# A change to a kernel

A Trainium2 kernel in raw Bass. Each change is traced through the code before it is run; then its result is given, and at the end why.

## The inputs

From the reference program:

~~~python
kernel_name = 'mk_decoder_preln_d1_seqx_r4_a8ff14'
~~~

The reference program's inputs, by name, type and shape:

~~~text
x: float32 [8, 512, 256]
ctx_1024: float32 [8, 512, 256]
L0_attn_Wqkv: float32 [256, 768]
L0_attn_bqkv: float32 [768]
L0_attn_Wln: float32 [256, 256]
L0_attn_bln: float32 [256]
L0_xattn_Wq: float32 [1024, 256]
L0_xattn_bq: float32 [1024]
L0_xattn_Wk: float32 [1024, 256]
L0_xattn_bk: float32 [1024]
L0_xattn_Wv: float32 [1024, 256]
L0_xattn_bv: float32 [1024]
L0_xattn_Wo: float32 [256, 1024]
L0_xattn_bo: float32 [256]
L0_ffn_router_w: float32 [256, 16]
L0_ffn_router_b: float32 [16]
L0_ffn_w1: float32 [16, 256, 512]
L0_ffn_b1: float32 [16, 512]
L0_ffn_w2: float32 [16, 512, 256]
L0_ffn_b2: float32 [16, 256]
~~~

## The kernel

This version passes the check below. Parts that the changes do not touch are left out, as marked.

~~~python
from contextlib import ExitStack
import numpy as np
import concourse.bass as bass
from concourse import mybir
F32 = mybir.dt.float32
F32R = mybir.dt.float32r
BF16 = mybir.dt.bfloat16
I32 = mybir.dt.int32
ACT = mybir.ActivationFunctionType
ALU = mybir.AluOpType
AX = mybir.AxisListType
P = 128
B, S, D = 8, 512, 256
# ... lines 14 to 17 left out
PAIRS = H // 2
E, TOPK, FF = 16, 4, 512
FC = FF // P
TOKENS = B * S
ALL_TILES = TOKENS // P
ROWS = 256
RT = ROWS // P
REGION = TOKENS + ROWS
MOE_TILES = (TOKENS * TOPK + E * (ROWS - 1)) // ROWS
WE = KC * FF
# ... lines 28 to 33 stand in the diff
    def __init__(self, nc, stack, name, events, step=1):
        self.sem = stack.enter_context(nc.semaphore(name))
        self.order = list(events)
        self.value = {event: (i + 1) * step for i, event in enumerate(self.order)}
        self.given = 0
    def of(self, event):
        assert self.order[self.given] == event, (self.sem, self.order[self.given], event)
        self.given += 1
        return self.sem
class Waits:
    def __init__(self, engine):
        self.engine, self.passed = engine, {}
    def wait_ge(self, signal, event, when=True):
        if when and self.passed.get(id(signal), 0) < signal.value[event]:
            self.engine.wait_ge(signal.sem, signal.value[event])
            self.passed[id(signal)] = signal.value[event]
class Phase:
    def __init__(self, nc, stack, sems, name):
        self.nc, self.stack, self.sems, self.name = nc, stack, sems, name
    def sb(self, name, shape, dtype=F32):
        return self.stack.enter_context(self.nc.sbuf_tensor(f"{self.name}_{name}", shape, dtype))
    def bank(self, name):
        return self.stack.enter_context(self.nc.psum_tensor(f"{self.name}_{name}", [P, 512], F32))
    def counts(self, name, events):
        return Signal(self.nc, self.sems, f"{self.name}_{name}", events)
    def landed(self, name, events):
        return Signal(self.nc, self.sems, f"{self.name}_{name}", events, 16)
# ... lines 61 to 67 left out
def over_tiles(row, tiles):
    return row.rearrange("p (a c) -> p a c", a=1).broadcast_to([P, tiles, row.shape[1]])
def over_columns(ap, n):
    return ap.rearrange("p (t a) -> p t a", a=1).broadcast_to([P, ap.shape[1], n])
def first_attention(nc, sems, d, x1_dram, W):
    with ExitStack() as stack:
        p = Phase(nc, stack, sems, "a1")
        sb, signal, landed = p.sb, p.counts, p.landed
# ... lines 76 to 82 left out
        rstd, power = sb("ln_rstd", [P, N_TILES]), sb("ln_power", [P, N_TILES])
# ... lines 84 to 110 left out
        tiles = [(b, t) for b in batches for t in range(N_TILES)]
        blocks = [(b, c) for b in batches for c in range(KC)]
        const = signal("const", ["zero", "ident"])
        ones_set = signal("ones_set", ["power", "ones", "half"])
        stage_in, stage_hi = landed("stage_in", ["wqkv", "wln"]), signal("stage_hi", ["wqkv", "wln"])
        stage_lo = signal("stage_lo", ["wqkv", "wln"])
        bias_in = landed("bias_in", ["bqkv", "bvT", "bln"])
        x_loaded = [landed(f"x_loaded{i}", batches[i::2]) for i in range(2)]
# ... lines 119 to 121 left out
        qk_pe, qk_ev = signal("qk_pe", tiles), signal("qk_ev", tiles)
        v_pe, v_ev, v_hi, v_lo = (signal(n, halves) for n in ("v_pe", "v_ev", "v_hi", "v_lo"))
        qk_st, qk_ag, qk_nm, s2_var, s2_inv = (signal(n, halves) for n in ("qk_st", "qk_ag", "qk_nm", "s2_var", "s2_inv"))
        squared = signal("squared", [(b, t, part) for b, t in tiles for part in ("q", "q4", "k")])
# ... lines 126 to 149 left out
        def sync(sp):
            w = Waits(sp)
            for step, at in plan:
                if step == "find_mean":
# ... lines 154 to 156 left out
                    sp.dma_start(x_in[b % 2][:], d['x'][b].rearrange("(t p) c -> p t c", p=P)
                                 ).then_inc(x_loaded[b % 2].of(b), 16)
# ... lines 159 to 342 left out
        def vector(dve):
# ... lines 344 to 348 left out
            for step, at in plan:
                if step == "find_mean":
                    b = at
                    x = x_in[b % 2]
                    w.wait_ge(x_loaded[b % 2], b)
# ... lines 354 to 362 left out
                    dve.tensor_scalar(rstd[:], mv[:, :, 1], LN_EPS, None, ALU.add).then_inc(x_var.of(b), 1)
# ... lines 364 to 383 left out
                elif step == "project":
# ... lines 385 to 387 left out
                    for t in (2 * u, 2 * u + 1):
# ... lines 389 to 391 left out
                        if t % 2 == 1:
                            w.wait_ge(v_pe, (b, u))
                            w.wait_ge(v_lo, (b - 1, 1), b >= 1)
                            dve.tensor_tensor(v32[:, t - 1:t + 1, :], V[:].rearrange("p (a c) -> p a c", a=2),
                                              over_tiles(bqkv[:, 512:768], 2), op=ALU.add).then_inc(v_ev.of((b, u)), 1)
# ... lines 397 to 401 left out
                elif step == "spread":
# ... lines 403 to 412 left out
                    dve.tensor_scalar(neg_mean[:, js], qk_mv[:, js, 0], -1.0, None, ALU.mult).then_inc(qk_nm.of((b, u)), 1)
# ... lines 414 to 419 left out
                elif step == "scale":
# ... lines 421 to 431 left out
                    dve.tensor_tensor(s4[:, ts], s4[:, ts], aq, op=ALU.mult).then_inc(s4_a.of((b, u)), 1)
# ... lines 433 to 439 left out
                    dve.tensor_tensor(qf[:, ts], s4[:, ts], aq, op=ALU.mult).then_inc(qf_ev.of((b, u)), 1)
# ... lines 441 to 449 left out
                elif step == "state":
# ... lines 451 to 467 left out
                    for c in range(KC):
                        i = dve.tensor_scalar(kv32[:, c, :], KV[:, c * D:(c + 1) * D], knorm[:, c:c + 1], None, ALU.mult)
# ... lines 470 to 472 left out
                elif step == "chunk":
                    name, _ = chunks[at]
                    if name == "WqT":
                        w.wait_ge(chunk_loaded, at)
                        dve.tensor_scalar(chunk_in, chunk_in, HD ** -0.5, None, ALU.mult
                                          ).then_inc(chunk_scaled.of(at), 1)
                elif step == "attend":
                    b = at
                    w.wait_ge(y_pe, (b - 1, 1), b >= 1)
                    for m_ in range(KC):
                        w.wait_ge(yT_hi, (b, m_))
                        dve.scalar_tensor_tensor(yT[1][:, m_, :], QK[m_][:], bvT[:, m_:m_ + 1], f32(yT[0][:, m_, :]),
                                                 op0=ALU.add, op1=sub).then_inc(yT_lo.of((b, m_)), 1)
                elif step == "output":
# ... lines 487 to 489 left out
                    for u, bank in enumerate((Y, V)):
                        ts = slice(2 * u, 2 * u + 2)
                        w.wait_ge(y_pe, (b, u))
                        dve.tensor_tensor(x1[b % 2][:, ts, :], bank[:].rearrange("p (a c) -> p a c", a=2),
                                          xb[b % 3][:, ts, :], op=ALU.add).then_inc(y_ev.of((b, u)), 1)
        def gpsimd(pool):
# ... lines 496 to 498 left out
            pool.affine_select(out=ident[:], in_=ident[:], compare_op=ALU.not_equal, fill=1.0, base=0,
                               pattern=[[-1, P]], channel_multiplier=1).then_inc(const.of("ident"), 1)
            pool.memset(power[:], -0.5).then_inc(ones_set.of("power"), 1)
            pool.memset(ones[:], 1.0).then_inc(ones_set.of("ones"), 1)
            pool.memset(half[:], 0.5).then_inc(ones_set.of("half"), 1)
            for step, at in plan:
                if step == "find_mean":
# ... lines 506 to 508 left out
                    pool.tensor_tensor(rstd[:], rstd[:], power[:], op=ALU.pow).then_inc(x_rstd.of(b), 1)
                elif step == "residual":
                    b = at
                    w.wait_ge(x_loaded[b % 2], b)
                    w.wait_ge(bias_in, "bln")
                    w.wait_ge(y_ev, (b - 3, 1), b >= 3)
                    pool.tensor_tensor(xb[b % 3][:], x_in[b % 2][:], over_tiles(bln[:], N_TILES), op=ALU.add
# ... lines 516 to 528 left out
                elif step == "scale":
# ... lines 530 to 533 left out
                    pool.tensor_tensor(k4[:, ts, :], k2[:, ts, :], k2[:, ts, :], op=ALU.mult).then_inc(k4_ev.of((b, u)), 1)
# ... lines 535 to 549 left out
SCORE_AT = {3: 0, 2: 512, 0: 896, 1: 1024}
# ... lines 551 to 558 left out
BANK_TILES = ((0,), (1, 3), (2,))
ROUTE = ("logits", "top", "shift")
CHOOSE = ("sum", "inv", "prob", "top8", "guard", "marked", "mask", "mask16", "kept", "kept_sum", "kept_inv", "weight",
# ... lines 562 to 568 stand in the diff
    plan += [("transpose_x", (0, 0)), ("transpose_x", (0, 1)), ("project_q", 0)]
    for hh in range(B * H + 2):
        b, h = divmod(hh, H)
        first, second = [], []
        if hh < B * H:
# ... lines 574 to 592 left out
            for i, place in enumerate((1, 4, 7, 10, 13)):
                for later, step in enumerate(("fetch_w2", "split_w2", "store_w2")):
# ... lines 595 to 613 left out
    return plan + [("load_w2", 1), ("output", (b, 0)), ("output", (b, 1)), ("find3", b), ("norm3", b),
                   ("transpose_x3", (b, 0)), ("transpose_x3", (b, 1)), ("route", b), ("choose", b), ("place", b),
                   ("tables", None), ("turn_gates", b), ("add_b2", (b, 0)), ("add_b2", (b, 1))]
def cross_attention(nc, sems, spent, d, x1_dram, out, rows_dram, w2_dram, routing, W, projecting, hold):
    with ExitStack() as stack:
        p = Phase(nc, stack, sems, "xa")
        sb, signal, landed = p.sb, p.counts, p.landed
# ... lines 621 to 629 left out
        rw, rb = sb("rw", [P, KC, E]), sb("rb", [P, E])
        identb, maskb = sb("identb", [P, P], BF16), sb("maskb", [P, P], BF16)
        tri, onesb = sb("tri", [P, P], BF16), sb("onesb", [P, P], BF16)
# ... lines 633 to 638 stand in the diff
                          (("stats", [P, N_TILES, 6]), ("mv", [P, N_TILES, 2]), ("rstd", [P, N_TILES]))) for n in (2, 3)}
        x1 = [cols(f"x1_{i}") for i in range(2)]
        xT = [tuple(upper(f"xT{i}{j}", [P, KC, S]) for j in range(2)) for i in range(2)]
# ... lines 642 to 652 left out
        pads = x1[0][:].rearrange("p t c -> p (t c)")[:, 0:RT * PAY].rearrange("p (a c) -> p a c", c=PAY)
        w2_raw, w2_split = sb("w2_raw", [P, FF]), sb("w2_split", [P, 2, FF], F32R)
        parts2 = list(range(2 * E))
        gates, gatesT = sb("gates", [P, N_TILES, P], F32R), sb("gatesT", [P, S], F32R)
        b2, b2_hi, b2s = xn3[:, 0, 0:D], gatesT[:, 0:D], sb("b2s", [P, D], F32R)
        rows_i = [sb(f"rows{i}", [P, N_TILES, TOPK], I32) for i in range(2)]
# ... lines 659 to 666 left out
        W2 = [hold("w2_hi")]
        heads.close()
# ... lines 669 to 675 stand in the diff
        batches, every = list(range(B)), list(range(B * H))
        blocks = [(b, c) for b in batches for c in range(KC)]
        pairs = list(range(B * PAIRS))
        parts = [(n, j) for n in pairs for j in range(2)]
# ... lines 680 to 686 stand in the diff
        b2_in, b2_ready = landed("b2_in", range(len(GATE_AT))), signal("b2_ready", ["cast", "hi", "lo"])
        x1_in = [landed(f"x1_in{i}", batches[i::2]) for i in range(2)]
        ctx_in, c_hi = landed("ctx_in", batches), signal("c_hi", batches)
# ... lines 690 to 695 left out
        stacked = [landed(f"stacked{i}", [(n, j) for n, j in parts if n % 2 == i]) for i in range(2)]
# ... lines 697 to 705 left out
        x2_out = landed("x2_out", batches)
        id_set = signal("id_set", batches)
        w2_in, w2_out = landed("w2_in", parts2), landed("w2_out", parts2)
# ... lines 709 to 711 left out
        r_dve = signal("r_dve", [(b, n) for b in batches for n in ROUTE + CHOOSE + PLACE] + list(TABLES))
        r_act, r_rows = signal("r_act", batches), signal("r_rows", batches)
        scattered = landed("scattered", [(b, t, k) for b in batches for t in range(N_TILES) for k in range(TOPK)])
        padded = landed("padded", range(E))
        last_scatter = (N_TILES - 1, TOPK - 1)
        bank_of, turn = {}, 0
        freed_by = []
        for step, at in plan:
# ... lines 720 to 726 stand in the diff
                turn += 1
        def bank(step, at):
            return work[bank_of[step, at] % 3]
        def sync(sp):
            w = Waits(sp)
            for step, at in plan:
# ... lines 733 to 770 left out
                elif step == "tables":
                    w.wait_ge(r_dve, "pad")
                    w.wait_ge(pad_set, "id")
                    for e_ in range(E):
                        row = sp.value_load(pad_i[0:1, e_:e_ + 1], min_val=0, max_val=E * REGION - ROWS)
                        sp.dma_start(rows_dram[bass.ds(row, ROWS), :].rearrange("(p a) c -> p a c", p=P), pads
# ... lines 777 to 780 left out
        def tensor(pe):
# ... lines 782 to 788 left out
            for step, at in plan:
                if step == "transpose_x":
                    b, c = at
                    w.wait_ge(ln[2]["norm"], b)
                    PJ = work_bank(step, at)
                    for t in range(N_TILES):
                        m = pe.transpose(PJ[:, t * P:(t + 1) * P], xn[:, t, c * P:(c + 1) * P], ident[:])
                    m.then_inc(x_pe.of(at), 1)
                elif step in ("project_k", "project_q"):
# ... lines 798 to 807 left out
                    PJ = work_bank(step, at)
                    for c in range(KC):
                        for i, (ww, xx) in enumerate(split3(weights, src)):
                            m = pe.matmul(PJ[:], ww[:, c, pr * P:(pr + 1) * P], xx[:, c, :],
                                          start=(c == 0 and i == 0), stop=(c == KC - 1 and i == 2))
                    m.then_inc(projected.of(n), 1)
                elif step == "project_v":
# ... lines 815 to 818 left out
                    PJ = work_bank(step, at)
                    for c in range(KC):
                        for i, (xx, ww) in enumerate(split3(cT[b % 2], W["WvT"])):
                            m = pe.matmul(PJ[:], xx[:, c, t * P:(t + 1) * P], ww[:, c, half * 512:half * 512 + 512],
# ... lines 823 to 840 left out
                elif step == "transpose_probs":
                    hh = at
                    w.wait_ge(s_norm, hh)
                    PJ = work_bank(step, at)
                    for k, target in enumerate((TB[0], TB[1], PJ)):
# ... lines 846 to 864 left out
                elif step == "output":
# ... lines 866 to 868 left out
                    PJ = work_bank(step, at)
                    for t in (2 * u, 2 * u + 1):
                        for pr in range(PAIRS):
                            m = pe.matmul(PJ[:, (t % 2) * D:(t % 2 + 1) * D], oT[:, pr, t * P:(t + 1) * P], WoT[:, pr, :],
                                          start=(pr == 0), stop=(pr == PAIRS - 1))
                    m.then_inc(out_pe.of(at), 1)
                elif step == "transpose_x3":
                    b, c = at
                    w.wait_ge(ln[3]["norm"], b)
                    PJ = work_bank(step, at)
                    for t in range(N_TILES):
                        m = pe.transpose(PJ[:, t * P:(t + 1) * P], xn3[:, t, c * P:(c + 1) * P], ident[:])
                    m.then_inc(x3_pe.of(at), 1)
                elif step == "route":
                    b = at
                    w.wait_ge(x3_ev, (b, KC - 1))
                    PJ = work_bank(step, at)
                    for t in range(N_TILES):
                        for c in range(KC):
                            m = pe.matmul(PJ[:, t * E:(t + 1) * E], xn3T[:, c, t * P:(t + 1) * P], rw[:, c, :],
                                          start=(c == 0), stop=(c == KC - 1))
                    m.then_inc(lg_pe.of(b), 1)
                elif step == "place":
                    b = at
                    w.wait_ge(r_dve, (b, "mask16"))
                    PJ = work_bank(step, at)
                    for t in range(N_TILES + 1):
                        terms = [(tri, t)] if t < N_TILES else []
                        terms += [(onesb, s_) for s_ in range(min(t, N_TILES))]
                        for i, (ww, s_) in enumerate(terms):
                            m = pe.matmul(PJ[:, t * E:(t + 1) * E], ww[:], maskb16[:, s_, :], start=(i == 0),
                                          stop=(i == len(terms) - 1))
                    m.then_inc(pos_pe.of(b), 1)
                elif step == "turn_gates":
                    b = at
                    w.wait_ge(r_dve, (b, "gate_lo"))
                    PJ = work_bank(step, at)
                    for t in range(N_TILES):
                        m = pe.transpose(PJ[:, t * P:(t + 1) * P], f32(gates[:, t, :]), ident[:])
                    m.then_inc(gates_pe.of(b), 1)
                elif step == "add_b2":
# ... lines 910 to 912 left out
                    PJ = work_bank(step, at)
                    for t in (2 * u, 2 * u + 1):
                        m = pe.matmul(PJ[:, (t % 2) * D:(t % 2 + 1) * D], gatesT[:, t * P:(t + 1) * P], b2s[:],
                                      start=True, stop=True)
                    m.then_inc(b2_pe.of(at), 1)
# ... lines 918 to 924 stand in the diff
            w = Waits(act)
            act.dma_start(WoT[:], d['WoT'].rearrange("(k p) n -> p k n", p=P)).then_inc(bias_in.of("WoT"), 16)
            act.dma_start(bqT[:], d['bq'].rearrange("(k p) -> p k", p=P), allow_slow_non_contiguous=True
# ... lines 928 to 935 left out
            w.wait_ge(const_p, "b2")
            for i, at in enumerate(GATE_AT):
                act.dma_start(b2[at:at + E], d['b2']).then_inc(b2_in.of(i), 16)
            for step, at in plan:
# ... lines 940 to 949 left out
                elif step in ("project_k", "project_q"):
                    n = at
                    PJ, pr = bank(step, at), n % PAIRS
# ... lines 953 to 955 left out
                    for j in range(2):
                        mine = slice(HD * j, HD * j + HD)
                        if step == "project_k":
                            act.activation(ks[n % 2][j][mine, 0, :], PJ[mine, :], ACT.Identity, bias=bkT[mine, pr:pr + 1]
                                           ).then_inc(k_hi.of((n, j)), 1)
                        else:
                            act.activation(qs[n % 2][j][mine, :], PJ[mine, :], ACT.Identity, bias=bqT[mine, pr:pr + 1]
# ... lines 963 to 996 left out
                elif step == "choose":
                    b = at
                    w.wait_ge(r_dve, (b, "shift"))
                    w.wait_ge(const_p, "count")
# ... lines 1001 to 1011 left out
        def vector(dve):
            w = Waits(dve)
            def stats_of(n, b, x):
# ... lines 1015 to 1024 left out
                dve.tensor_scalar(rstd[:], mv[:, :, 1], LN_EPS, None, ALU.add).then_inc(ln[n]["var"].of(b), 1)
# ... lines 1026 to 1032 left out
            for step, at in plan:
# ... lines 1034 to 1037 left out
                elif step == "find2":
# ... lines 1039 to 1041 left out
                    if b == 0:
                        w.wait_ge(bias_in, "rb")
                        dve.tensor_scalar(bqT[:], bqT[:], HD ** -0.5, None, ALU.mult).then_inc(bias_ready.of("bqT"), 1)
                        lo_rows = slice(GATE_AT[2], P)
                        w.wait_ge(b2_in, len(GATE_AT) - 1)
                        dve.tensor_copy(b2_hi, b2).then_inc(b2_ready.of("cast"), 1)
                        w.wait_ge(b2_ready, "cast")
                        dve.tensor_copy(b2s[0:GATE_AT[2], :], b2[0:GATE_AT[2]]).then_inc(b2_ready.of("hi"), 1)
# ... lines 1050 to 1062 left out
                elif step in ("project_k", "project_q"):
                    n = at
                    PJ, pr = bank(step, at), n % PAIRS
# ... lines 1066 to 1090 left out
                elif step == "normalise":
# ... lines 1092 to 1095 left out
                    for i in range(N_TILES):
                        row = prob[hh % 2][:, SCORE_AT[i]:SCORE_AT[i] + (i + 1) * P]
# ... lines 1098 to 1105 left out
                elif step == "output":
# ... lines 1107 to 1112 left out
                    dve.tensor_tensor(x2[:, ts, :], bank(step, at)[:].rearrange("p (a c) -> p a c", a=2),
                                      x1[b % 2][:, ts, :], op=ALU.add).then_inc(x2_ev.of(at), 1)
# ... lines 1115 to 1122 left out
                elif step == "route":
# ... lines 1124 to 1126 left out
                    dve.tensor_tensor(lg[:], bank(step, at)[:, 0:N_TILES * E].rearrange("p (t e) -> p t e", t=N_TILES),
                                      over_tiles(rb[:], N_TILES), op=ALU.add).then_inc(r_dve.of((b, "logits")), 1)
# ... lines 1129 to 1133 left out
                elif step == "choose":
# ... lines 1135 to 1138 left out
                    dve.tensor_reduce(red[:], pr, AX.X, ALU.add).then_inc(r_dve.of((b, "sum")), 1)
# ... lines 1140 to 1142 left out
                    dve.tensor_tensor(pr, pr, over_columns(red[:], E), op=ALU.mult).then_inc(r_dve.of((b, "prob")), 1)
# ... lines 1144 to 1158 left out
                    dve.tensor_tensor(pr, pr, mask[:], op=ALU.mult).then_inc(r_dve.of((b, "kept")), 1)
                    w.wait_ge(r_dve, (b, "kept"))
                    dve.tensor_reduce(red[:], pr, AX.X, ALU.add).then_inc(r_dve.of((b, "kept_sum")), 1)
# ... lines 1162 to 1164 left out
                    dve.tensor_tensor(gate, pr, over_columns(red[:], E), op=ALU.mult).then_inc(r_dve.of((b, "weight")), 1)
                    w.wait_ge(r_dve, (b, "weight"))
                    w.wait_ge(const_p, "gates")
                    w.wait_ge(gates_pe, b - 1, b >= 1)
                    hi, lo, again = (gates[:, :, at_:at_ + E] for at_ in GATE_AT)
# ... lines 1170 to 1177 left out
                elif step == "add_b2":
# ... lines 1179 to 1182 left out
                    dve.tensor_tensor(x2[:, ts, :], bank(step, at)[:].rearrange("p (a c) -> p a c", a=2), x2[:, ts, :],
                                      op=ALU.add).then_inc(b2_ev.of(at), 1)
                elif step == "place":
                    b = at
                    PJ = bank(step, at)
                    w.wait_ge(pos_pe, b)
                    w.wait_ge(const_p, "count")
                    w.wait_ge(r_dve, (b - 1, "count"), b >= 1)
                    dve.tensor_tensor(pos[:], PJ[:, 0:N_TILES * E].rearrange("p (t e) -> p t e", t=N_TILES),
                                      over_tiles(count[:], N_TILES), op=ALU.add).then_inc(r_dve.of((b, "pos")), 1)
                    w.wait_ge(r_dve, (b, "pos"))
                    dve.tensor_tensor(count[:], PJ[:, N_TILES * E:(N_TILES + 1) * E], count[:], op=ALU.add
                                      ).then_inc(r_dve.of((b, "count")), 1)
                    dve.tensor_tensor(key[:], pos[:], over_tiles(ebase[:], N_TILES), op=ALU.add
                                      ).then_inc(r_dve.of((b, "key")), 1)
                    w.wait_ge(r_dve, (b, "key"))
                    dve.tensor_tensor(key[:], key[:], mask[:], op=ALU.mult).then_inc(r_dve.of((b, "key_masked")), 1)
# ... lines 1200 to 1203 left out
                    w.wait_ge(r_dve, (b, "key8"))
                    w.wait_ge(scattered, (b - 2, *last_scatter), b >= 2)
# ... lines 1206 to 1212 stand in the diff
                    dve.memset(one, 1.0).then_inc(r_dve.of("one"), 1)
                    dve.tensor_scalar(scr_i[:], count[:], float(ROWS - 1), None, ALU.add).then_inc(r_dve.of("tiles_up"), 1)
# ... lines 1215 to 1218 left out
                    dve.tensor_copy(tiles, scr_i[:]).then_inc(r_dve.of("tiles"), 1)
                    w.wait_ge(r_dve, "tiles")
                    dve.tensor_tensor_scan(cum, one, tiles, 0.0, ALU.mult, ALU.add).then_inc(r_dve.of("cum"), 1)
                    w.wait_ge(r_dve, "cum")
                    dve.tensor_scalar(hit, cum, number[:, 0:1], None, ALU.is_le).then_inc(r_dve.of("hit"), 1)
                    w.wait_ge(r_dve, "hit")
                    dve.tensor_reduce(owner, hit, AX.X, ALU.add).then_inc(r_dve.of("owner"), 1)
                    w.wait_ge(r_dve, "owner")
                    dve.tensor_tensor(hit, hit, tiles, op=ALU.mult).then_inc(r_dve.of("hit_tiles"), 1)
                    w.wait_ge(r_dve, "hit_tiles")
                    dve.tensor_reduce(before, hit, AX.X, ALU.add).then_inc(r_dve.of("before"), 1)
                    dve.tensor_scalar(some, owner, float(E), None, ALU.is_lt).then_inc(r_dve.of("some"), 1)
                    w.wait_ge(r_dve, "some")
# ... lines 1232 to 1237 stand in the diff
                                             ).then_inc(r_dve.of("row_at"), 1)
                    w.wait_ge(r_dve, "row_at")
                    dve.tensor_tensor(row, row, count[:, 0:1], op=ALU.subtract).then_inc(r_dve.of("row_past"), 1)
                    w.wait_ge(r_dve, "row_past")
                    dve.scalar_tensor_tensor(row, row, some, count[:, 0:1], op0=ALU.mult, op1=ALU.add
                                             ).then_inc(r_dve.of("row_some"), 1)
                    PJ = bank(step, at)
# ... lines 1245 to 1250 stand in the diff
            w.wait_ge(const, "zero")
            pool.affine_select(out=ident[:], in_=ident[:], compare_op=ALU.not_equal, fill=1.0, base=0,
                               pattern=[[-1, P]], channel_multiplier=1).then_inc(const.of("ident"), 1)
# ... lines 1254 to 1257 left out
            pool.affine_select(out=identb[:], in_=identb[:], compare_op=ALU.not_equal, fill=1.0, base=0,
                               pattern=[[-1, P]], channel_multiplier=1).then_inc(mask_set.of("identb"), 1)
            pool.affine_select(out=maskb[:], in_=maskb[:], compare_op=ALU.is_ge, fill=NEG, base=0,
                               pattern=[[-1, P]], channel_multiplier=1).then_inc(mask_set.of("maskb"), 1)
            pool.affine_select(out=tri[:], in_=tri[:], compare_op=ALU.is_ge, fill=0.0, base=-1,
                               pattern=[[1, P]], channel_multiplier=-1).then_inc(mask_set.of("tri"), 1)
            for e_ in range(E):
                i = pool.memset(ebase[:, e_:e_ + 1], float(e_ * REGION + 1))
            i.then_inc(const_p.of("ebase"), 1)
            pool.iota(number[:], [[0, 1]], base=0, channel_multiplier=1, allow_small_or_imprecise_dtypes=True
                      ).then_inc(const_p.of("number"), 1)
            pool.iota(region[:], [[REGION, E]], base=0, channel_multiplier=0, allow_small_or_imprecise_dtypes=True
                      ).then_inc(const_p.of("region"), 1)
            for i_ in range(4):
                pool.memset(probs[:, :, E + i_:E + i_ + 1], float(-1 - i_))
                i = pool.memset(sentinel[:, :, i_:i_ + 1], float(-1 - i_))
            i.then_inc(const_p.of("guards"), 1)
            pool.memset(count[:], 0.0).then_inc(const_p.of("count"), 1)
# ... lines 1276 to 1281 stand in the diff
                    hi, lo = cT[b % 2]
                    w.wait_ge(c_hi, b)
                    w.wait_ge(k_pe, (b - 2) * PAIRS + PAIRS - 1, b >= 2)
                    pool.tensor_tensor(lo[:], ctx32[:], f32(hi[:]), op=ALU.subtract).then_inc(c_lo.of(b), 1)
                elif step in ("find2", "find3"):
                    n, b = int(step[-1]), at
                    w.wait_ge(ln[n]["var"], b)
                    pool.tensor_tensor(norms[n][2][:], norms[n][2][:], power[:], op=ALU.pow
                                       ).then_inc(ln[n]["rstd"].of(b), 1)
                elif step == "norm2":
# ... lines 1292 to 1294 left out
                    pool.tensor_tensor(x1[b % 2][:], x1[b % 2][:], over_tiles(bo[:], N_TILES), op=ALU.add
                                       ).then_inc(x1_bias.of(b), 1)
                elif step == "output" and at == (B - 1, 0):
# ... lines 1298 to 1300 left out
                    pool.iota(pads[:, :, ID:ID + 1].bitcast(I32), [[1, RT]], base=TOKENS, channel_multiplier=RT
                              ).then_inc(pad_set.of("id"), 1)
                elif step == "place":
                    b = at
                    w.wait_ge(scattered, (b - 1, *last_scatter), b >= 1)
                    pool.iota(xn3[:, :, ID:ID + 1].bitcast(I32), [[P, N_TILES]], base=b * S, channel_multiplier=1
# ... lines 1307 to 1318 left out
        with nc.Block() as block:
            block.tensor(tensor)
            block.scalar(scalar)
# ... lines 1322 to 1328 stand in the diff
        sb, signal, landed = p.sb, p.counts, p.landed
        (W2_hi, w2_hi_in), (W2_lo, w2_lo_in) = held["w2_hi"], held["w2_lo"]
        ident = sb("ident", [P, P])
        b1T = sb("b1T", [P, E * FC])
        x_in = [sb(f"x{i}", [P, RT, PAY]) for i in range(NX)]
        xT = [tuple(sb(f"xT{i}{j}", [P, KC, ROWS], F32R) for j in range(2)) for i in range(2)]
        w1_raw = [sb(f"w1_raw{i}", [P, KC, FF]) for i in range(NW)]
# ... lines 1336 to 1339 left out
        y = [sb(f"y{i}", [P, RT, D]) for i in range(NY)]
# ... lines 1341 to 1343 left out
        owner_i, row_i = routing["owner"], routing["first_row"]
        flat = lambda t: t[:].rearrange("p a b -> p (a b)")
        tiles = list(range(MOE_TILES))
        halves = [(j, u) for j in tiles for u in range(FC // 2)]
# ... lines 1348 to 1354 stand in the diff
        h_pe, gelu, h_hi, h_lo = (signal(n, halves) for n in ("h_pe", "gelu", "h_hi", "h_lo"))
        y_pe, y_ev = signal("y_pe", tiles), signal("y_ev", tiles)
        plan = [("load_x", j) for j in range(4)] + [("load_w1", j) for j in range(NW)]
        plan += [("split_w1", 0), ("split_w1", 1), ("load_w1", NW), ("transpose", 0)]
        for j in range(MOE_TILES + 1):
            plan += [(step, at) for step, at in (("load_w1", j + 4), ("load_x", j + 4), ("transpose", j + 1), ("hidden", j),
                                                 ("split_w1", j + 2), ("results", j - 1)) if 0 <= at < MOE_TILES]
        def sync(sp):
            w = Waits(sp)
            sp.dma_start(b1T[:], d['b1T']).then_inc(b1_in.of(0), 16)
            for step, j in plan:
# ... lines 1366 to 1372 stand in the diff
                elif step == "load_w1":
                    w.wait_ge(w1_hi, j - NW, j >= NW)
                    w.wait_ge(w1_lo, j - NW, j >= NW)
                    own = sp.value_load(owner_i[0:1, j:j + 1], min_val=0, max_val=E - 1)
                    sp.dma_start(w1_raw[j % NW][:], d['w1'][bass.ds(own, 1)].rearrange("a (k p) n -> p (a k) n", p=P)
                                 ).then_inc(w1_loaded[j % NW].of(j), 16)
        def tensor(pe):
            w = Waits(pe)
            w.wait_ge(const, "ident")
            for step, j in plan:
                if step == "transpose":
                    bank = XB[j % 2]
                    w.wait_ge(x_loaded[j % NX], j)
                    w.wait_ge(x_lo, j - 2, j >= 2)
                    for c in range(KC):
                        for a in range(RT):
                            m = pe.transpose(bank[:, c * ROWS + a * P:c * ROWS + (a + 1) * P],
                                             x_in[j % NX][:, a, c * P:(c + 1) * P], ident[:])
                    m.then_inc(t_pe.of(j), 1)
                elif step == "hidden":
# ... lines 1393 to 1396 left out
                    for u in range(FC // 2):
                        bank = HB[2 * (j % 2) + u]
                        w.wait_ge(gelu, (j - 2, u), j >= 2)
                        for f in (2 * u, 2 * u + 1):
                            terms = [(ww, xx, c) for c in range(KC) for ww, xx in split3(w1[j % 2], xT[j % 2])]
                            for i, (ww, xx, c) in enumerate(terms):
# ... lines 1403 to 1405 left out
                elif step == "results":
# ... lines 1407 to 1410 left out
                    own = pe.value_load(owner_i[0:1, j:j + 1], min_val=0, max_val=E - 1)
                    for a in range(RT):
                        terms = [(hh, W2, f) for f in range(FC) for hh, W2 in split3(hT[j % 2], (W2_hi, W2_lo))]
                        for i, (hh, W2, f) in enumerate(terms):
# ... lines 1415 to 1420 left out
        def scalar(act):
            w = Waits(act)
            for step, j in plan:
# ... lines 1424 to 1428 left out
                elif step == "hidden":
                    w.wait_ge(b1_ev, j)
                    for u in range(FC // 2):
# ... lines 1432 to 1438 left out
                        w.wait_ge(gelu, (j, u))
                        w.wait_ge(y_pe, j - 2, j >= 2)
# ... lines 1441 to 1447 stand in the diff
                        i = act.activation(y[j % NY][:, a, :], YB[j % 2][:, a * D:(a + 1) * D], ACT.Copy,
                                           scale=x_in[j % NX][:, a, bass.ds(own + GATE, 1)])
                    i.then_inc(y_ev.of(j), 1)
        def vector(dve):
            w = Waits(dve)
            for step, j in plan:
                if step == "split_w1":
                    w.wait_ge(w1_loaded[j % NW], j)
                    w.wait_ge(b1_in, 0)
                    w.wait_ge(h_pe, (j - 2, FC // 2 - 1), j >= 2)
                    dve.tensor_copy(flat(w1[j % 2][0]), flat(w1_raw[j % NW])).then_inc(w1_hi.of(j), 1)
                    w.wait_ge(w1_hi, j)
                    dve.tensor_tensor(flat(w1[j % 2][1]), flat(w1_raw[j % NW]), f32(flat(w1[j % 2][0])),
                                      op=ALU.subtract).then_inc(w1_lo.of(j), 1)
                    w.wait_ge(gelu, (j - 2, FC // 2 - 1), j >= 2)
                    own = dve.value_load(owner_i[0:1, j:j + 1], min_val=0, max_val=E - 1)
# ... lines 1464 to 1474 left out
        def gpsimd(pool):
            w = Waits(pool)
            pool.memset(ident[:], 0.0).then_inc(const.of("zero"), 1)
            w.wait_ge(const, "zero")
            pool.affine_select(out=ident[:], in_=ident[:], compare_op=ALU.not_equal, fill=1.0, base=0,
# ... lines 1480 to 1493 stand in the diff
            block.vector(vector)
            block.gpsimd(gpsimd)
            block.sync(sync)
def decoder_layer(nc, d, out):
    with ExitStack() as stack:
# ... lines 1499 to 1508 left out
        spent = range(first.num, early.enter_context(nc.semaphore("spent")).num + 1)
        sb = lambda n, shape, dt=F32: stack.enter_context(nc.sbuf_tensor("routing_" + n, shape, dt))
# ... lines 1511 to 1516 stand in the diff
            tile = stack.enter_context(nc.sbuf_tensor("experts_" + name, [P, E * WE], F32R, side="right"))
            held[name] = tile, Signal(nc, stack, name + "_loaded", range(E), 16)
            return held[name]
        cross_attention(nc, stack, spent, d, x1_dram, out, rows_dram, w2_dram, routing, W, projecting, hold)
        early.close()
        experts(nc, stack, d, rows_dram, out, routing, held)
def kernel(**inputs):
# ... lines 1524 to 1529 left out
    own |= {n: take(f"L0_ffn_{n}") for n in ("router_w", "router_b", "w1", "w2", "b2")}
# ... lines 1531 to 1542 left out
~~~

## The check

Each version is built for the chip and then run in the instruction-level simulator with its race detector on. The run must end, and the outputs must be finite and agree with the reference within bounds. A version can fail by a data race, a semaphore race, a deadlock, NaN or inf, wrong values, a read of memory that it has not written, or a refusal by the build. The simulator fills memory that was never written with NaN and refuses most reads of bytes that still belong to an earlier tile.

## Change 1, to the kernel above

~~~diff
--- before.py
+++ after.py
@@ -28,6 +28,8 @@
 ID, GATE = D, D + 1
 PAY = D + 1 + E
 GATE_AT = (0, 32, 64)
+NY = 3
+ADD_STEP = 16 * RT
 LN_EPS, EPS_SUM, EPS_NORM = 1e-5, 1e-7, 1e-12
 NEG = -1e30
 class Signal:
@@ -562,7 +564,8 @@
           "gate_hi", "gate_again", "gate_lo")
 PLACE = ("pos", "count", "key", "key_masked", "key8")
 TABLES = ("pad", "one", "tiles_up", "tiles_i", "tiles", "cum", "hit", "owner", "hit_tiles", "before", "some",
-          "owner_some", "row", "row_up", "row_at", "row_past", "row_some", "owner_out", "row_out")
+          "owner_some", "row", ("meets", 1), ("meets", 2), "row_up", "row_at", "row_past", "row_some", "owner_out", "row_out",
+          ("landed", 1), ("landed", 2))
 def attention_plan():
     plan = [("load", 0), ("split_ctx", 0), ("find2", 0), ("norm2", 0), ("project_k", 0)]
     plan += [("project_v", (0, t)) for t in range(N_TILES)]
@@ -633,6 +636,7 @@
         ebase = sb("ebase", [P, E])
         probs, sentinel = sb("probs", [P, N_TILES, E + 4]), sb("sentinel", [P, N_TILES, 4])
         number, region = sb("number", [P, 1]), sb("region", [1, E])
+        landed_before = sb("landed_before", [1, -(-MOE_TILES // NY) * NY])
         count = routing["count"]
         power = sb("power", [P, N_TILES])
         norms = {n: tuple(sb(f"ln{n}_{part}", shape) for part, shape in
@@ -669,7 +673,7 @@
         W2.append(hold("w2_lo"))
         scr = sb("scr", [P, 4, E])
         scr_i, pad_i = sb("scr_i", [P, E], I32), sb("pad_i", [1, E], I32)
-        of_tile = sb("of_tile", [P, 4])
+        of_tile = sb("of_tile", [P, 6])
         SB = [p.bank(f"S{i}") for i in range(3)]
         TB = [p.bank(f"T{i}") for i in range(2)]
         work = [p.bank(f"work{i}") for i in range(3)]
@@ -680,7 +684,7 @@
         of_scores = [(hh, i) for hh in every for i in (3, 2, 1, 0)]
         v_tiles = [at for step, at in plan if step == "project_v"]
         const, mask_set = signal("const", ["zero", "ident"]), signal("mask_set", ["fill", "identb", "maskb", "tri"])
-        const_p = signal("const_p", ["ebase", "number", "region", "guards", "count", "power", "b2", "gates"])
+        const_p = signal("const_p", ["ebase", "number", "region", "guards", "count", "power", "b2", "gates", "landed"])
         pad_set = signal("pad_set", ["zero", "id"])
         bias_in = landed("bias_in", ["WoT", "bqT", "bkT", "bv", "bo", "rw", "rb"])
         bias_ready = signal("bias_ready", ["bqT"])
@@ -720,7 +724,7 @@
             by = {"turn_gates": (gates_ev, at), "add_b2": (b2_ev, at), "transpose_x": (x_lo, at), "project_k": (k_lo, (at, 1)), "project_q": (q_lo, (at, 1)),
                   "project_v": (v_ev, at), "transpose_probs": (t_dve, at), "weigh": (o_ev, at), "output": (x2_ev, at),
                   "transpose_x3": (x3_ev, at), "route": (r_dve, (at, "logits")), "place": (r_dve, (at, "count")),
-                  "tables": (r_dve, "row_out")}.get(step)
+                  "tables": (r_dve, ("landed", 2))}.get(step)
             if by is not None:
                 bank_of[step, at] = turn
                 freed_by.append(by)
@@ -918,7 +922,7 @@
                 elif step == "tables":
                     w.wait_ge(r_dve, "row_some")
                     PJ = work_bank(step, at)
-                    for i, column in enumerate((0, 2)):
+                    for i, column in enumerate((0, 2, 4, 5)):
                         m = pe.transpose(PJ[0:1, i * P:(i + 1) * P], of_tile[:, column:column + 1], ident[:])
                     m.then_inc(tables_pe.of(0), 1)
         def scalar(act):
@@ -1206,7 +1210,7 @@
                     dve.tensor_scalar(rows_i[b % 2][:], key8[:, :, 0:TOPK], -1.0, None, ALU.add).then_inc(r_rows.of(b), 1)
                 elif step == "tables":
                     tiles, cum, one, hit = (scr[:, i, :] for i in range(4))
-                    owner, before, row, some = (of_tile[:, i:i + 1] for i in range(4))
+                    owner, before, row, some, meets_1, meets_2 = (of_tile[:, i:i + 1] for i in range(6))
                     w.wait_ge(const_p, "count")
                     w.wait_ge(r_dve, (B - 1, "count"))
                     dve.tensor_tensor(pad_i[:], count[0:1, :], region[:], op=ALU.add).then_inc(r_dve.of("pad"), 1)
@@ -1232,6 +1236,10 @@
                     dve.tensor_tensor(owner, owner, some, op=ALU.mult).then_inc(r_dve.of("owner_some"), 1)
                     dve.tensor_tensor(row, number[:], before, op=ALU.subtract).then_inc(r_dve.of("row"), 1)
                     w.wait_ge(r_dve, "row")
+                    for back, meets in ((1, meets_1), (2, meets_2)):
+                        dve.tensor_scalar(meets, row, float(back - 1), float(ADD_STEP), ALU.is_le, ALU.mult
+                                          ).then_inc(r_dve.of(("meets", back)), 1)
+                    w.wait_ge(r_dve, ("meets", 2))
                     dve.tensor_scalar(row, row, float(ROWS), None, ALU.mult).then_inc(r_dve.of("row_up"), 1)
                     w.wait_ge(r_dve, "row_up")
                     dve.scalar_tensor_tensor(row, owner, float(REGION), row, op0=ALU.mult, op1=ALU.add
@@ -1245,6 +1253,12 @@
                     w.wait_ge(tables_pe, 0)
                     dve.tensor_copy(routing["owner"][:], PJ[0:1, 0:MOE_TILES]).then_inc(r_dve.of("owner_out"), 1)
                     dve.tensor_copy(routing["first_row"][:], PJ[0:1, P:P + MOE_TILES]).then_inc(r_dve.of("row_out"), 1)
+                    w.wait_ge(const_p, "landed")
+                    for back in (1, 2):
+                        dve.tensor_tensor(routing["landed"][back - 1][:, back:MOE_TILES],
+                                          PJ[0:1, (1 + back) * P + back:(1 + back) * P + MOE_TILES],
+                                          landed_before[:, 0:MOE_TILES - back], op=ALU.add
+                                          ).then_inc(r_dve.of(("landed", back)), 1)
         def gpsimd(pool):
             w = Waits(pool)
             pool.memset(ident[:], 0.0).then_inc(const.of("zero"), 1)
@@ -1276,6 +1290,8 @@
             pool.memset(power[:], -0.5).then_inc(const_p.of("power"), 1)
             pool.memset(b2, 0.0).then_inc(const_p.of("b2"), 1)
             pool.memset(f32(gates[:]), 0.0).then_inc(const_p.of("gates"), 1)
+            pool.iota(landed_before[:].rearrange("a (n y) -> a n y", y=NY), [[ADD_STEP, -(-MOE_TILES // NY)], [0, NY]], base=0,
+                      channel_multiplier=0, allow_small_or_imprecise_dtypes=True).then_inc(const_p.of("landed"), 1)
             for step, at in plan:
                 if step == "split_ctx" and at > 0:
                     b = at
@@ -1322,7 +1338,7 @@
             block.vector(vector)
             block.gpsimd(gpsimd)
             block.sync(sync)
-NX, NW, NY = 6, 3, 3
+NX, NW = 6, 3
 def experts(nc, sems, d, rows_dram, out, routing, held):
     with ExitStack() as stack:
         p = Phase(nc, stack, sems, "ex")
@@ -1348,7 +1364,8 @@
         const = signal("const", ["zero", "ident"])
         b1_in = landed("b1_in", [0])
         x_loaded = [landed(f"x_loaded{i}", tiles[i::NX]) for i in range(NX)]
-        added = landed("added", [(j, a) for j in tiles for a in range(RT)])
+        added = [landed(f"added{i}", [(j, a) for j in tiles[i::NY] for a in range(RT)]) for i in range(NY)]
+        clear = signal("clear", tiles[NY + 2:])
         t_pe, x_hi, x_lo = (signal(n, tiles) for n in ("t_pe", "x_hi", "x_lo"))
         w1_hi, w1_lo, b1_ev = (signal(n, tiles) for n in ("w1_hi", "w1_lo", "b1_ev"))
         w1_loaded = [landed(f"w1_loaded{i}", tiles[i::NW]) for i in range(NW)]
@@ -1366,7 +1383,7 @@
                 if step == "load_x":
                     w.wait_ge(t_pe, j - NX, j >= NX)
                     w.wait_ge(y_ev, j - NX, j >= NX)
-                    w.wait_ge(added, (j - NX, RT - 1), j >= NX)
+                    w.wait_ge(added[j % NY], (j - NX, RT - 1), j >= NX)
                     row = sp.value_load(row_i[0:1, j:j + 1], min_val=0, max_val=E * REGION - ROWS)
                     sp.dma_start(x_in[j % NX][:], rows_dram[bass.ds(row, ROWS), :].rearrange("(p a) c -> p a c", p=P)
                                  ).then_inc(x_loaded[j % NX].of(j), 16)
@@ -1441,7 +1458,7 @@
                         act.activation(hT[j % 2][0][:, fs, :], h32[:, fs, :], ACT.Copy).then_inc(h_hi.of((j, u)), 1)
                 elif step == "results":
                     w.wait_ge(y_pe, j)
-                    w.wait_ge(added, (j - NY, RT - 1), j >= NY)
+                    w.wait_ge(added[j % NY], (j - NY, RT - 1), j >= NY)
                     w.wait_ge(x_loaded[j % NX], j)
                     own = act.value_load(owner_i[0:1, j:j + 1], min_val=0, max_val=E - 1)
                     for a in range(RT):
@@ -1480,14 +1497,25 @@
                                pattern=[[-1, P]], channel_multiplier=1).then_inc(const.of("ident"), 1)
             for step, j in plan:
                 if step == "results":
+                    w.wait_ge(x_loaded[j % NX], j)
+                    earlier = [j - back for back in (1, 2) if j >= back]
+                    if j <= NY + 1:
+                        for before in earlier:
+                            w.wait_ge(added[before % NY], (before, RT - 1))
+                    else:
+                        values = [pool.value_load(routing["landed"][j - before - 1][0:1, j:j + 1], min_val=ADD_STEP,
+                                                  max_val=added[before % NY].value[before, RT - 1]) for before in earlier]
+                        for before, value in zip(earlier, values):
+                            pool.wait_ge(added[before % NY].sem, value)
+                        pool.sem_inc(clear.of(j), 1)
+                        w.wait_ge(clear, j)
                     w.wait_ge(y_ev, j)
-                    w.wait_ge(x_loaded[j % NX], j)
-                    w.wait_ge(added, (j - 1, RT - 1), j >= 1)
                     for a in range(RT):
                         pool.indirect_dma_start(out, bass.IndirectOffsetOnAxis(x_in[j % NX][:, a, ID:ID + 1].bitcast(I32), 0),
                                                 y[j % NY][:, a, :], None, compute_op=ALU.add
-                                                ).then_inc(added.of((j, a)), 16)
-            w.wait_ge(added, (MOE_TILES - 1, RT - 1))
+                                                ).then_inc(added[j % NY].of((j, a)), 16)
+            for j in tiles[-NY:]:
+                w.wait_ge(added[j % NY], (j, RT - 1))
         with nc.Block() as block:
             block.tensor(tensor)
             block.scalar(scalar)
@@ -1511,6 +1539,7 @@
         routing = {}
         routing["count"] = sb("count", [P, E])
         routing["owner"] = sb("owner", [1, MOE_TILES], I32)
+        routing["landed"] = [sb(f"landed{i}", [1, MOE_TILES], I32) for i in range(2)]
         routing["first_row"] = sb("first_row", [1, MOE_TILES], I32)
         held = {}
         def hold(name):
~~~

### Trace

1. The diff, hunk by hunk.
 - `NY = 3` moves up, and `ADD_STEP = 16 * RT` is 32.
 - `TABLES` gains `("meets", 1)`, `("meets", 2)`, `("landed", 1)` and `("landed", 2)`.
 - `landed_before` is new, [1, 81] F32. `of_tile` grows from 4 to 6 columns.
 - `const_p` gains "landed". The work bank of "tables" is freed by `("landed", 2)`.
 - TensorE transposes four columns instead of two.
 - VectorE computes `meets_1` and `meets_2`, then two integer rows in `routing["landed"]`.
 - GpSimd fills `landed_before` by an iota.
 - In the experts phase `added` becomes three semaphores, and `clear` is new.
 - The scatter's wait on tile j-1 becomes static waits for j <= 4 and register waits after that. The final wait covers three tiles.

2. Constants. TOKENS is 4096, ROWS 256, RT 2 and REGION 4352. MOE_TILES = (16384 + 16*255) // 256 = 20464 // 256 = 79. `-(-79 // 3) * 3` is 81, so the iota has 27 groups of 3. Entry i holds (i // 3) * 32 and the maximum is 832, exact in F32.

3. Event order. Does `of` assert? VectorE gives "row", meets 1, meets 2, "row_up", and at the end "owner_out", "row_out", landed 1, landed 2. That is the order of `TABLES`. GpSimd gives "landed" last in `const_p`, after "gates". Both match.

4. The meets columns. `dve.tensor_scalar(meets, row, float(back - 1), float(ADD_STEP), ALU.is_le, ALU.mult)` follows the wait on "row" and yields 32 or 0. The wait on `("meets", 2)` precedes the in-place write of `row`, so the overwrite is ordered. TensorE waits on "row_some", a later value of the same semaphore, so both columns are written before `of_tile[:, 4:5]` and `[:, 5:6]` are read.

5. The bank. Four transposes of 128 F32 columns fill 512 columns, exactly one 2 KiB bank. Columns 4 and 5 land at 256 and 384. The reader uses `(1 + back) * P + back`, which is 257 and 386, with 78 and 77 elements. Destination `[:, back:79]` and `landed_before[:, 0:79 - back]` have the same lengths. Only one input is in PSUM, as the Trainium skill's PSUM page requires for VectorE. Output is SBUF I32 and all operands start on partition 0. The wait on "landed" precedes the read of the constants.

6. The meaning of an entry. Column j of row back holds ((j-back)//3)*32, plus 32 if `row` <= back-1. On its semaphore, tile i ends at (i//3 + 1)*32. For j = 5, back 1: tile 4, base 32, with meets 64, and `value[4, 1]` is 64. For back 2: tile 3, base 32, full 64. So `min_val=ADD_STEP` and `max_val` bound the loaded value. Columns below `back` stay unwritten, but loads begin at j = 5.

7. Can a register wait be met by the wrong increments? At tile j GpSimd has issued nothing beyond j-1, so semaphore (j-1)%3 ends with tile j-1's two DMAs, and (j-2)%3 with tile j-2's. A full value therefore means all 32 increments. A base value means tile j-back-3 has landed; ScalarE waited for that tile before `y_ev` of tile j-back, which GpSimd has already waited on. No hang: each awaited value comes from DMAs already issued. `clear` is raised by GpSimd just before its own wait, in event order 5, 6, and so on.

8. Buffer reuse. `y[j % 3]` is guarded by `added[j % NY]` at (j-3, 1). `x_in[j % 6]` is guarded by the same semaphore at (j-6, 1), since 6 is a multiple of 3. The last three tiles are waited for at the end. These close.

9. What the skipped waits leave in flight. Tile j is ordered after j-3 through ScalarE's wait and `y_ev`. Tiles j-1 and j-2 are ordered only if the table says 32. For used tiles, does a skipped wait ever drop a needed order? With `row` = r inside an expert, r >= back means tile j-back belongs to the same expert. It holds other tokens, and being earlier it is full of real rows. A partly padded last tile of the preceding expert is met by r = 0 at back 1 or r = 1 at back 2. A one-tile expert at j-1 is met by r = 0. Used tiles close.

10. Tiles past the last used one. The lines compute `some` as owner < E, so surplus tiles exist by design. The used count is the sum of ceil(n_e / 256), which reaches 79 only for extreme remainders; ordinary routing leaves several surplus tiles. For them every expert hits, `before` is the total T, and `row = number - before` is 0, 1, 2, and so on. `meets` is taken from that `row`, before `some` is applied.

11. What do surplus tiles scatter to? `row_some` computes (row - count[0]) * some + count[0], so every surplus tile loads from `rows_dram` row count[0]. "tables" wrote `pads` there, with ids from `base=TOKENS, channel_multiplier=RT`: 4096 to 4351. Every surplus tile thus carries the same 256 ids and accumulates into the same 256 rows of `out`. The call shows no bound that would drop them. The declaration of `out` is left out.

12. Order among them. Tile T has row 0 and meets both predecessors. Tile T+1 has row 1: back 1 tests 1 <= 0, which is false, so it loads only the base value of tile T's semaphore and does not wait for tile T. Tile T+2 has row 2 and waits for neither T nor T+1. If T is 72, tile 73 issues adds into rows 4096 to 4351 while tile 72's adds to them may be open. The removed wait on (j-1, RT-1) was the only order between them; one GpSimd queue gives none. The Trainium skill's DMA page says two DMAs through one engine are not ordered, and an accumulate beside another access of the same bytes must wait on the earlier semaphore.

13. Effect on values. The shared rows lie past the real tokens, so lost additions there need not alter a checked value. This points to a race report rather than wrong numbers. What remains uncertain is whether two indirect accumulates to those rows count as conflicting, and how many surplus tiles the drawn routing leaves.

14. Weighing. Tables, shapes, event order and semaphore values all close. The one fault is the missing order between consecutive surplus tiles, whose pad rows are identical; it needs at least two surplus tiles. The forecast is a data race on `out` in DRAM.

Verdict before the run: it fails with a data race (chance of passing: 38 in 100).

### Result

The version failed with a data race.

~~~text
RaceCondition: Single-core race (core 0)
READ(out) without proper synchronization with prior op WRITE(out) that updates ex_added1 to 784, but this READ only waited on ex_added1 >= 768. Both are SDMA packets (numbered per (queue, engine) ring, over the whole run, in the order their producers registered them): prior is packet #274 on SWDGE queue 0 (qPoolDynamic) engine 0; current is packet #276 on SWDGE queue 0 (qPoolDynamic) engine 0: same ring (engine 0), but no packet from #274 up to (not including) #276 carries DMB, and a bit on the later packet itself orders nothing before it. Remedy: DMB on the earlier packet (or one between them [cut]
Prior Instruction I-33250 :  PL DMACopy out=[dt.float32@out_set:[[256, 4352], [1, 256]]] in=[dt.float32@ex_y1_set:[[512, 128], [1, 256]], dt.int32@ex_x1_set+256:[[546, 128], [1, 1]], R[Pool_last_index_33248]] queue=qPoolDynamic mode=Copy oob_is_err=True cce_op=AluOpType.add single_packet=False ant_dge_precooked=False  update:S[ex_added1]+=16
Current Instruction I-33280 :  PL DMACopy out=[dt.float32@out_set:[[256, 4352], [1, 256]]] in=[dt.float32@ex_y2_set:[[512, 128], [1, 256]], dt.int32@ex_x2_set+256:[[546, 128], [1, 1]], R[Pool_last_index_33278]] queue=qPoolDynamic mode=Copy oob_is_err=True cce_op=AluOpType.add single_packet=False ant_dge_precooked=False  update:S[ex_added2]+=16
~~~

## Trying a fix

Step 12 found this: `ex_added1` 784 is tile 73's first scatter, 24*32+16. The current scatter updates `ex_added2` from y2 and x2, tile 74, which waited only for base 768. The cut message fits tile 74 having row 1. A repair must make surplus tiles meet both predecessors.

~~~diff
--- before.py
+++ after.py
@@ -1235,5 +1235,6 @@
                     w.wait_ge(r_dve, "some")
                     dve.tensor_tensor(owner, owner, some, op=ALU.mult).then_inc(r_dve.of("owner_some"), 1)
-                    dve.tensor_tensor(row, number[:], before, op=ALU.subtract).then_inc(r_dve.of("row"), 1)
+                    dve.scalar_tensor_tensor(row, number[:], before, some, op0=ALU.subtract, op1=ALU.mult
+                                             ).then_inc(r_dve.of("row"), 1)
                     w.wait_ge(r_dve, "row")
                     for back, meets in ((1, meets_1), (2, meets_2)):
~~~

With `some` 0 a surplus tile gets `row` 0, so both `meets` are 32 and tile 74 waits for 800. Used tiles keep their `row`. `row_some` still gives count[0] for surplus tiles, since it multiplies by `some`. `before` and `some` are complete under the wait on "some", and the event count stays the same. The awaited DMAs are already issued, so no deadlock arises. The remaining risk is a conflict among tiles 75 to 78 that the stop hid. Chance of passing: 91 in 100.

The patched version passed the check.

The run confirms the forecast: the pass includes tiles 75 to 78, where no second fault appeared; the patched version was not run on a chip. The patch cures the fault, because surplus tiles now wait for both predecessors' adds into the shared pad rows. The words "must make surplus tiles meet both predecessors" ask for more than the rule does: a full wait on tile j-1 would be enough, because GpSimd has by then already passed tile j-1's own wait on tile j-2. It gives up only the overlap of surplus tiles' scatters with one another, which is where the race was, and leaves the skipped waits inside an expert as the change made them.

## Why change 1 failed

The deciding rule is from the Trainium skill's DMA page: wait for the earlier DMA's semaphore before another access of bytes that an accumulate touches. Before the change, `w.wait_ge(added, (j - 1, RT - 1), j >= 1)` gave that order. On a chip additions can be lost, but only in pad ids from TOKENS on; whether anything reads those rows is not printed, so harm is unclear.

The trace in hindsight. The forecast was right. Step 12 decided it; its example T = 72 was hypothetical, and the message fits T = 73.

Step 9 is false as worded: "Tiles j-1 and j-2 are ordered only if the table says 32". For j <= 4 the static waits order them; the table governs from j = 5. This does not touch the finding.

Step 10's "ordinary routing leaves several surplus tiles" was a guess; the likely T = 73 leaves six of 79. Step 11's left-out declaration is settled by `[256, 4352]`: `out` has 4096 + 256 rows. Step 13's first doubt is settled, since the checker does count the two accumulates; its remark on checked values is not tested, because the failing run stopped at the race and the patched version has the order.

To carry over. When a wait on the previous accumulating DMA becomes a value computed from tile position, evaluate it for the surplus tiles too: their position may be meaningless while they all add into the same pad rows.
